# A change to a kernel

A Trainium2 kernel in Tile for eight cores. Each change is traced through the code before it is run; then its result is given, and at the end why.

## The inputs

From the reference program:

~~~python
kernel_name = 'mk_cond_seq_d2_seqx_r2_1871d7'
~~~

The reference program's inputs, by name, type and shape, before any split over the cores:

~~~text
x: bfloat16 [8, 512, 576]
cond_1152: bfloat16 [8, 576]
L0_cond_W_qkv: bfloat16 [576, 1728]
L0_cond_b_qkv: bfloat16 [1728]
L0_cond_W_proj: bfloat16 [576, 576]
L0_cond_b_proj: bfloat16 [576]
L0_cond_W_fc1: bfloat16 [576, 2304]
L0_cond_b_fc1: bfloat16 [2304]
L0_cond_W_fc2: bfloat16 [2304, 576]
L0_cond_b_fc2: bfloat16 [576]
L0_cond_W_ada: bfloat16 [576, 3456]
L0_cond_b_ada: bfloat16 [3456]
L1_cond_P: bfloat16 [576, 64]
L1_cond_W: bfloat16 [2016, 576]
L1_cond_b: bfloat16 [2016]
~~~

## The kernel

This version passes the check below. Parts that the changes do not touch are left out, as marked.

~~~python
import numpy as np
import concourse.bass as bass
from concourse import mybir
from concourse.libnrt import (
    PhysicalAddress,
    get_dma_mask_from_physical,
    logical_to_physical_core_id,
)
BF = mybir.dt.bfloat16
F32 = mybir.dt.float32
U32 = mybir.dt.uint32
ALU = mybir.AluOpType
ACT = mybir.ActivationFunctionType
L, C, H, D, FF, R = 512, 576, 16, 36, 2304, 64
NV = 2016
EPS = 1e-6
def input_shard_spec():
    return {
        "x": (("core_a", "core_b", "hbm"), None, None),
        "L1_cond_W": (("core_a", "core_b", "hbm"), None),
        "L1_cond_b": (("core_a", "core_b", "hbm"),),
    }
def _kw(j):
    return 128 if j < 4 else 64
def _kb(j):
    return 128 if j < 4 else 65
def kernel(tc, ins, outs):
    nc = tc.nc
    V, S, G, T = nc.vector, nc.scalar, nc.gpsimd, nc.tensor
# ... lines 30 to 40 left out
    TAGS = {"hT": "a", "x3T": "a", "Wqkv": "h", "W2": "h", "W1": "i", "gath2": "i", "qkd": "j", "gath0": "j",
            "WadaA": "k", "gath1": "k", "xh": "l", "xh2": "l", "x2pT": "l", "WLT": "lt", "mrow": "lt", "zr": "lt", "x3": "b", "oT": "b", "ob": "o2", "va": "o2"}
    ET = mybir.EngineType
    with (
# ... lines 45 to 50 left out
        tc.tile_pool(name="dr", bufs=1, space=bass.MemoryType.DRAM) as dp,
    ):
        def wt(shape, dt, name):
            return wp.tile(shape, dt, name=name, tag=TAGS.get(name, name))
        def halves(ap):
            return ap.rearrange("p (n c) -> p n c", n=2)
# ... lines 57 to 65 left out
        off_s = wt([64, 1], U32, "off_s")
        WadaA = wt([128, 5, 2 * C], BF, "WadaA")
        WadaS = wt([128, 5, 288], BF, "WadaS")
        Wqkv = wt([128, 5, 3 * C], BF, "Wqkv")
        Wpr = wt([128, 5, C], BF, "Wpr")
        b2b = wt([128, C], BF, "b2b")
        P = wt([128, 5, R], BF, "P")
        WL = wt([126, 2, C], BF, "WL")
        WLT = wt([128, 5, 252], BF, "WLT")
        def load_w(t, w, b, c0, c1, o, eng):
            n = c1 - c0
            eng.dma_start(out=t[:, 0:4, o:o + n], in_=w[0:512, c0:c1].rearrange("(k p) c -> p k c", p=128))
            eng.dma_start(out=t[0:64, 4, o:o + n], in_=w[512:576, c0:c1])
            eng.dma_start(out=t[64:65, 4, o:o + n], in_=b[c0:c1].rearrange("(o c) -> o c", o=1))
# ... lines 80 to 87 left out
        for k in range(0, 4, 2):
            nc.sync.dma_start(out=WadaA[:, k:k + 2, :], in_=wada[k * 128:(k + 2) * 128, 0:2 * C].rearrange("(k p) c -> p k c", p=128))
        nc.sync.dma_start(out=WadaA[0:64, 4, :], in_=wada[512:576, 0:2 * C])
        nc.sync.dma_start(out=WadaA[64:65, 4, :], in_=bada[0:2 * C].rearrange("(o c) -> o c", o=1))
        load_w(Wqkv, wqkv, bqkv, 0, C, 0, nc.sync)
        load_w(Wqkv, wqkv, bqkv, C, 2 * C, C, nc.sync)
# ... lines 94 to 112 left out
        def pad(name, n=1, bufs=2, dt=F32):
            if name not in pads:
                pads[name] = [0, []]
                for b in range(bufs):
                    t = wp.tile([128, n, 128], dt, name="%s_%d" % (name, b))
                    G.memset(t[:], 0.0)
                    pads[name][1].append(t)
            e = pads[name]
            e[0] += 1
            return e[1][e[0] % len(e[1])]
        for nm, n, bufs, dt in (("Gram", 1, 1, F32), ("Gramh", 1, 1, BF), ("Wh", 2, 2, BF), ("t1h", 1, 1, BF), ("cth", 1, 1, BF)):
            pad(nm, n, bufs, dt)
        PT = wt([128, 640], F32, "PT")
# ... lines 126 to 130 left out
        pcol = pb.tile([128, 5, 8], F32, name="pcol", tag="qr")
        V.memset(pcol[:, 4, :], 0.0)
        def dummy(n):
            for _ in range(n):
                wrm = pmm.tile([128, 512], F32, name="wrm", tag="mm")
                T.matmul(wrm[:, 0:256], lhsT=ones_b[:], rhs=ones_b[:, None, :].broadcast_to([128, 2, 128]), start=True, stop=True)
        CP = 640
# ... lines 138 to 140 left out
        def ln_stats(src, t0, nt, sl):
            for t in range(t0, t0 + nt):
                for g in range(2):
                    V.bn_stats(st[:, sl + t, g, :], src[:, t, g * 288:(g + 1) * 288])
                V.bn_aggr(mv[:, sl + t, :], st[:, sl + t, :, :])
                V.tensor_scalar(rs[:, sl + t:sl + t + 1], mv[:, sl + t, 1:2], EPS, None, ALU.add)
        def ln_rs(t0, nt, sl):
            a, b = sl + t0, sl + t0 + nt
            G.tensor_tensor(rs[:, a:b], rs[:, a:b], mhalf[:, 0:nt], ALU.pow)
        sm = wt([128, 8, 3], F32, "sm")
        def ln_stats_act(src, t, nt, sl):
            jka = s2.tile([128, C], BF, name="jka", bufs=1)
            i = sl + t
            S.activation(jka[:], src[:, t, :], ACT.Copy, accum_out=sm[:, i, 0:1])
            S.activation(sm[:, i, 1:2], sm[:, i, 0:1], ACT.Copy, scale=-1.0 / C)
            S.activation(jka[:], src[:, t, :], ACT.Square, bias=sm[:, i, 1:2], accum_out=sm[:, i, 2:3])
            S.activation(rs[:, i:i + 1], sm[:, i, 2:3], ACT.Copy, scale=1.0 / C, bias=EPS)
            S.activation(mv[:, i, 0:1], sm[:, i, 0:1], ACT.Copy, scale=1.0 / C)
        def ln_norm(dst, src, t0, nt, sl):
            for t in range(t0, t0 + nt):
                V.tensor_scalar(dst[:, t, :], src[:, t, :], mv[:, sl + t, 0:1], rs[:, sl + t:sl + t + 1], ALU.subtract, ALU.mult)
        ada = wt([128, 6, 5], F32, "ada")
        def mod_T(dst, src, t0, nt, s_sc, s_sh, j, two=False):
            w = _kw(j)
            pt = pa.tile([128, L], BF, name="ptr", tag="ss") if two else pmm.tile([128, L], BF, name="ptr", tag="mm")
            for t in range(nt):
                T.transpose(pt[0:w, t * 128:(t + 1) * 128], src[:, t0 + t, j * 128:j * 128 + w], idb)
            d_ = dst[0:w, j, t0 * 128:(t0 + nt) * 128]
            def evac(on_act):
                if on_act:
                    S.activation(d_, pt[0:w, 0:nt * 128], ACT.Identity, scale=ada[0:w, s_sc, j:j + 1], bias=ada[0:w, s_sh, j:j + 1])
                else:
                    V.tensor_scalar(d_, pt[0:w, 0:nt * 128], ada[0:w, s_sc, j:j + 1], ada[0:w, s_sh, j:j + 1], ALU.mult, ALU.add)
            return evac
        idb = conb[:, 0:128]
        idf = con[:, 0:128]
        id64 = con[0:64, 0:64]
        mSU = con[0:64, 128:192]
        mN = con[0:64, 192:256]
        xh = wt([128, 4, C], BF, "xh")
        def q(t, i=0):
            return t[0:64, i, 0:64]
        def mmq(out, lt, li, rt, ri):
            T.matmul(out, lhsT=lt[:, li, :], rhs=rt[:, ri, 0:64], start=True, stop=True)
        def psq(name, n=1):
            return pb.tile([128, n, 64], F32, name=name, tag="qr")
        U = wt([128, 5, 128], BF, "U")
        UT = wt([64, C], BF, "UT")
        UTs = wt([128, C], BF, "UTs")
        Gf = wt([128, C], BF, "Gf")
        Ar = wt([64, 64], F32, "Ar")
        jk = wt([64, 64], F32, "jk")
        gok = wt([128, 2], F32, "gok")
        G.memset(gok[:], 0.0)
        def qr_steps(NH=3, NF=2, NSW=9, NSH=5, LS=4):
            pG = psq("pG")
            for j in range(5):
                T.matmul(pG[0:64, 0], lhsT=P[0:_kw(j), j, :], rhs=P[0:_kw(j), j, :], start=(j == 0), stop=(j == 4))
            Gm = pad("Gram")
            V.tensor_copy(q(Gm), pG[0:64, 0])
            Gh = pad("Gramh")
            V.tensor_copy(q(Gh), q(Gm))
            dg = wt([64, 1], F32, "dg")
            V.tensor_tensor_reduce(out=jk[:], in0=q(Gm), in1=id64, scale=1.0, scalar=0.0, op0=ALU.mult, op1=ALU.add, accum_out=dg[:])
            G.tensor_tensor(dg[:], dg[:], mhalf[0:64, 0:1], ALU.pow)
            yield
            pt = pb.tile([64, 640], BF, name="ppt", tag="qr")
            for j in range(5):
                w = _kw(j)
                T.transpose(pt[:, j * 128:j * 128 + w], P[0:w, j, :], idb[0:w, 0:w])
            S.activation(PT[0:64, 0:C], pt[:, 0:C], ACT.Copy)
            Wb = pad("Wh")
            V.tensor_scalar(q(Wb, 0), id64, dg[:], None, ALU.mult)
            V.tensor_scalar(q(Wb, 1), id64, dg[:], None, ALU.mult)
            yield
            for it in range(NH + NF):
                h = "h" if it < NH else ""
                p1 = psq("p1")
                mmq(p1[:, 0], Gh if h else Gm, 0, Wb, 1)
                t1 = pad("t1" + h)
                V.tensor_copy(q(t1), p1[0:64, 0])
                yield
                p2 = psq("p2")
                mmq(p2[:, 0], Wb, 1, t1, 0)
                ct = pad("ct" + h)
                V.tensor_tensor(q(ct), p2[0:64, 0], mN, ALU.mult)
                if it == NH + NF - 1:
                    jg = wt([64, 64], F32, "jg")
                    V.scalar_tensor_tensor(jg[:], id64, -0.5, q(ct), ALU.mult, ALU.add)
                    gn = wt([64, 4], F32, "gn")
                    V.tensor_tensor_reduce(out=jg[:], in0=jg[:], in1=jg[:], scale=1.0, scalar=0.0, op0=ALU.mult, op1=ALU.add, accum_out=gn[:, 0:1])
                yield
                pw = psq("pw", 2)
                mmq(pw[:, 1], Wb, 0, ct, 0)
                Wn = pad("Wh" if it < NH - 1 else "Wb")
                mmq(pw[:, 0], ct, 0, Wb, 0)
                V.scalar_tensor_tensor(Wn[0:64, :, 0:64], Wb[0:64, :, 0:64], 1.5, pw[0:64], ALU.mult, ALU.subtract)
                Wb = Wn
                yield
            Q1 = wt([64, 2, 64], F32, "Q1")
            pu = psq("pu", 6)
            T.matmul(pu[:, 5], lhsT=Wb[:, 1, :], rhs=PT[:, 0:64], start=True, stop=True)
            for j in range(5):
                T.matmul(pu[:, j], lhsT=PT[:, j * 128:(j + 1) * 128], rhs=Wb[:, 1, 0:64], start=True, stop=True)
            V.tensor_copy(Q1[:], pu[0:64, 0:6:5, :])
            V.tensor_copy(U[:, :, 0:64], pu[:, 0:5, :])
            yield
            put = pb.tile([128, 640], BF, name="put", tag="qr")
            for j in range(5):
                T.transpose(put[:, j * 128:(j + 1) * 128], U[:, j, :], idb)
            V.tensor_copy(UT[:], put[0:64, 0:C])
            VV = Q1
            d0 = wt([64, 1], F32, "d0")
            V.tensor_tensor_reduce(out=jk[:], in0=Q1[:, 0, :], in1=id64, scale=1.0, scalar=0.0, op0=ALU.mult, op1=ALU.add, accum_out=d0[:])
            d = d0
            for it in range(NSW + 1):
                sg = qp.tile([64, 1], F32, name="sg")
                V.tensor_scalar(sg[:], d[:], 0.0, 2.0, ALU.is_ge, ALU.mult)
                if it == NSW:
                    V.tensor_scalar(sg[:], sg[:], -1.0, None, ALU.add)
                    G.tensor_tensor(gn[:, 1:2], d[:], dprev[:], ALU.subtract)
                    G.tensor_tensor(gn[:, 1:2], gn[:, 1:2], gn[:, 1:2], ALU.mult)
                    G.tensor_tensor(gn[:, 2:3], d[:], d[:], ALU.mult)
                    break
                u = qp.tile([64, 1], F32, name="u")
                V.scalar_tensor_tensor(u[:], sg[:], -1.0, d[:], ALU.add, ALU.add)
                h = "h" if it < NSH else ""
                Us, LT = pad("Us" + h), pad("LT" + h)
                V.reciprocal(u[:], u[:])
                V.scalar_tensor_tensor(q(Us), VV[:, 0, :], u[:], mSU, ALU.mult, ALU.mult)
                V.tensor_tensor(q(LT), VV[:, 1, :], mSU, ALU.mult)
                yield 1.6
                pv2 = psq("pv2", 2)
                mmq(pv2[:, 0], LT, 0, Us, 0)
                mmq(pv2[:, 1], Us, 0, LT, 0)
                dprev = d
                d = qp.tile([64, 1], F32, name="d")
                V.tensor_tensor_reduce(out=jk[:], in0=pv2[0:64, 0], in1=id64, scale=-1.0, scalar=d0[:], op0=ALU.mult, op1=ALU.add, accum_out=d[:])
                VV = qp.tile([64, 2, 64], F32, name="VV")
                V.tensor_tensor(VV[:], Q1[:], pv2[0:64], ALU.subtract)
            V.tensor_scalar(UTs[0:64, :], UT[:], sg[:], None, ALU.mult)
            Au = pad("t1")
            B, N, Zs = pad("Gram"), pad("ct"), pad("Us")
            EF = pad("Wb")
            N2 = pad("Us")
            SC = 2.0 ** -LS
            V.scalar_tensor_tensor(q(Au), Ar[:], SC, mSU, ALU.mult, ALU.mult)
            yield 1.2
            pAT = pb.tile([128, 128], F32, name="pAT", tag="qr")
            T.transpose(pAT[:], Au[:, 0, :], idf)
            V.tensor_tensor(q(B), q(Au), pAT[0:64, 0:64], ALU.subtract)
            yield 1.2
            pN = psq("pN")
            mmq(pN[:, 0], B, 0, B, 0)
            V.tensor_copy(q(N), pN[0:64, 0])
            yield 1.2
            pN2 = psq("pN2")
            mmq(pN2[:, 0], N, 0, N, 0)
            V.tensor_copy(q(N2), pN2[0:64, 0])
            V.tensor_tensor_reduce(out=jg[:], in0=q(N2), in1=q(N2), scale=1.0, scalar=0.0, op0=ALU.mult, op1=ALU.add, accum_out=gn[:, 3:4])
            G.tensor_scalar(gn[:, 0:1], gn[:, 0:1], 1e-6, None, ALU.is_le)
            G.tensor_scalar(gn[:, 1:2], gn[:, 1:2], 2.5e-11, None, ALU.is_le)
            G.tensor_scalar(gn[:, 2:3], gn[:, 2:3], 4e-10, None, ALU.is_ge)
            G.tensor_scalar(gn[:, 3:4], gn[:, 3:4], 0.0015, None, ALU.is_le)
            G.tensor_tensor(gn[:, 0:2], gn[:, 0:2], gn[:, 2:4], ALU.mult)
            G.tensor_tensor(gok[0:64, 1:2], gn[:, 0:1], gn[:, 1:2], ALU.mult)
            yield 1.2
            pN3 = psq("pN3")
            mmq(pN3[:, 0], N, 0, N2, 0)
            N3 = wt([64, 64], F32, "N3")
            V.tensor_copy(N3[:], pN3[0:64, 0])
            ev = wt([64, 64], F32, "ev")
            V.tensor_scalar(ev[:], N3[:], -1.0 / 720, None, ALU.mult)
            V.scalar_tensor_tensor(ev[:], q(N2), 1.0 / 24, ev[:], ALU.mult, ALU.add)
            V.scalar_tensor_tensor(ev[:], q(N), -0.5, ev[:], ALU.mult, ALU.add)
            V.scalar_tensor_tensor(q(Zs), N3[:], -1.0 / 5040, id64, ALU.mult, ALU.add)
            V.scalar_tensor_tensor(q(Zs), q(N2), 1.0 / 120, q(Zs), ALU.mult, ALU.add)
            V.scalar_tensor_tensor(q(Zs), q(N), -1.0 / 6, q(Zs), ALU.mult, ALU.add)
            yield 2.4
            pod = psq("pod")
            mmq(pod[:, 0], B, 0, Zs, 0)
            V.tensor_tensor(q(EF, 0), ev[:], pod[0:64, 0], ALU.subtract)
            V.tensor_tensor(q(EF, 1), ev[:], pod[0:64, 0], ALU.add)
            yield 1.2
            for it in range(LS):
                pe = psq("pe", 2)
                mmq(pe[:, 0], EF, 1, EF, 0)
                mmq(pe[:, 1], EF, 0, EF, 1)
                E2 = pad("Wb")
                V.scalar_tensor_tensor(E2[0:64, :, 0:64], EF[0:64, :, 0:64], 2.0, pe[0:64], ALU.mult, ALU.add)
                EF = E2
                yield 1.2
            Fs = pad("Gramh")
            V.tensor_copy(q(Fs), q(EF, 1))
            for n in range(2):
                cs = slice(n * 288, (n + 1) * 288)
                pg = pb.tile([128, 512], F32, name="pg", tag="qr")
                T.matmul(pg[:, 0:288], lhsT=Fs[:, 0, :], rhs=UTs[:, cs], start=True, stop=True)
                V.tensor_scalar(Gf[0:64, cs], pg[0:64, 0:288], sg[:], None, ALU.mult)
                yield 1.2
        qr_it = qr_steps()
        due = [0.0, 1.0]
        def qr(n=1):
            for _ in range(n):
                due[:] = [0.0, next(qr_it, None) or 0.7]
        def tick(us):
            due[0] += us
            if due[0] >= due[1]:
                qr()
        dummy(11)
        scT = wt([128, 5], BF, "scT")
        V.memset(scT[:], 1.0)
        scF = wt([128, 5, 8], F32, "scF")
        sce = wt([128, 5, 8], F32, "sce")
        scP = wt([128, 5, 2, 8], BF, "scP")
        for j in range(5):
            T.matmul(pcol[0:_kw(j), j, :], lhsT=call[:, j * 128:j * 128 + _kw(j)], rhs=idb[0:8, 0:8], start=True, stop=True)
        S.activation(sce[:], pcol[:], ACT.Exp, scale=-1.0)
        ln_stats_act(xt, 3, 1, 0)
        ln_stats(xt, 0, 1, 0)
        V.tensor_copy(con[:], conb[:])
        V.tensor_scalar(sce[:], sce[:], 1.0, None, ALU.add)
        V.reciprocal(sce[:], sce[:])
        V.tensor_tensor(scF[:], pcol[:], sce[:], ALU.mult)
        S.activation(scT[:, 0:4], scF[:, 0:4, bass.ds(pid, 1)].rearrange("p k o -> p (k o)"), ACT.Copy)
        S.activation(scT[0:64, 4:5], scF[0:64, 4, bass.ds(pid, 1)], ACT.Copy)
        ln_stats(xt, 1, 1, 0)
        ln_rs(0, 2, 0)
        ln_stats(xt, 2, 1, 0)
        ln_rs(2, 2, 0)
        ln_norm(xh, xt, 0, 4, 0)
        dummy(8)
        qr()
        dummy(13)
        G.tensor_copy(scP[:, :, 0, :], scF[:])
        G.tensor_tensor(scP[:, :, 1, :], scF[:], scP[:, :, 0, :], ALU.subtract)
        G.memset(scP[64:65, 4, 0, :], 1.0)
        G.memset(scP[64:65, 4, 1, :], 0.0)
        ptrs = [pa.tile([128, 4, 512], BF, name="ptr4", tag="ss"), pa.tile([128, 4, 512], BF, name="ptr4", tag="ss")]
        def x_tr(t):
            for j in range(5):
                w = _kw(j)
                T.transpose(ptrs[j % 2][0:w, j // 2, t * 128:(t + 1) * 128], xh[:, t, j * 128:j * 128 + w], idb)
        pda = pmm.tile([128, 2, 5], F32, name="pada", tag="mm")
        def pada(k):
            for s_ in range(2):
                for j in range(5):
                    w = _kw(j)
                    T.matmul(pda[0:w, s_, j:j + 1], lhsT=WadaA[0:_kb(k), k, s_ * C + j * 128:s_ * C + j * 128 + w],
                             rhs=scT[0:_kb(k), k:k + 1], start=False, stop=False)
        T.matmul(pda[:].rearrange("p s j -> p (s j)"), lhsT=ones_b[:], rhs=zb[:], start=True, stop=False)
        pada(0)
        pada(1)
        x_tr(0)
        x_tr(1)
        pada(2)
        x_tr(2)
        dummy(3)
        x_tr(3)
        pada(3)
        pada(4)
        T.matmul(pda[:].rearrange("p s j -> p (s j)"), lhsT=ones_b[:], rhs=zb[:], start=False, stop=True)
        dummy(5)
        due[0] = -1.5
        V.tensor_copy(ada[:, 0, :], pda[:, 0, :])
        V.tensor_scalar(ada[:, 1, :], pda[:, 1, :], 1.0, None, ALU.add)
        for j in range(5):
            w = _kw(j)
            if j % 2:
                S.activation(hT[0:w, j, :], ptrs[1][0:w, j // 2, :], ACT.Identity, scale=ada[0:w, 1, j:j + 1], bias=ada[0:w, 0, j:j + 1])
            else:
                V.tensor_scalar(hT[0:w, j, :], ptrs[0][0:w, j // 2, :], ada[0:w, 1, j:j + 1], ada[0:w, 0, j:j + 1], ALU.mult, ALU.add)
        for nm, n, bufs in (("Wb", 2, 2), ("t1", 1, 1), ("ct", 1, 1)):
            pad(nm, n, bufs)
        qkd = wt([128, 9, L], BF, "qkd")
        qkp = [wt([128, 8, L], BF, "qp"), wt([128, 8, L], BF, "kp")]
        nd = 0
        def qk_chunk(m, on_act):
            pq = pmm.tile([128, L], F32, name="pq", tag="mm")
            for k in range(5):
                T.matmul(pq[:], lhsT=Wqkv[0:_kb(k), k, m * 128:(m + 1) * 128], rhs=hT[0:_kb(k), k, :], start=(k == 0), stop=(k == 4))
                tick(0.3)
            if on_act:
                S.activation(qkd[:, m, :], pq[:], ACT.Copy)
            else:
                V.tensor_copy(qkd[:, m, :], pq[:])
            for sec in range(2):
                for h in range(H):
                    r0 = sec * C + 36 * h
                    a, b = max(r0, m * 128), min(r0 + 36, (m + 1) * 128)
                    if a < b:
                        p = 64 * (h % 2) + a - r0
                        eng = nc.sync if nonlocal_nd[0] % 3 else nc.gpsimd
                        nonlocal_nd[0] += 1
                        eng.dma_start(out=qkp[sec][p:p + b - a, h // 2, :], in_=qkd[a - m * 128:b - m * 128, m, :])
        nonlocal_nd = [0]
        va = wt([128, 4, H, 37], BF, "va")
        o = wt([128, 4, CP], BF, "o")
        def v_tile(t, n):
            pv = pmm.tile([128, 512], F32, name="pv", tag="mm")
            for k in range(5):
                T.matmul(pv[:, 0:288], lhsT=hT[0:_kb(k), k, t * 128:(t + 1) * 128],
                         rhs=Wqkv[0:_kb(k), k, 2 * C + n * 288:2 * C + (n + 1) * 288], start=(k == 0), stop=(k == 4))
            tick(0.7)
            V.tensor_copy(va[:, t, 8 * n:8 * n + 8, 0:36], pv[:, 0:288].rearrange("p (h d) -> p h d", d=36))
        qT, kT = qkp
        HQ = 256
        pTs = {}
        rcs = wt([128, 16, 2, 2, 1], F32, "rcs")
        rflat = rcs[:].rearrange("p u t e o -> p (u t e o)")
        def scores(u, dm=0):
            hf, hp = divmod(u, 8)
            q0 = hf * HQ
            pT = s2.tile([128, 2, 2, 2, HQ], BF, name="pT", bufs=5)
            pTs[u] = pT
            for kk in range(2):
                ps = pa.tile([128, 2, 2, HQ], F32, name="ps", tag="ss")
                for i in range(2):
                    kt = 2 * kk + i
                    for e in range(2):
                        T.matmul(ps[:, e, i, :], lhsT=kT[64 * e:64 * e + 36, hp, kt * 128:(kt + 1) * 128],
                                 rhs=qT[64 * e:64 * e + 36, hp, q0:q0 + HQ], start=True, stop=True)
                S.activation(pT[:, kk], ps[:], ACT.Exp, scale=1.0 / 6.0)
                if kk == 0:
                    dummy(dm)
            tick(0.6)
        def values(u, tk=True):
            hf, hp = divmod(u, 8)
            pT = pTs.pop(u)
            po = pmm.tile([128, 2, 2, 37], F32, name="po", tag="mm")
            for qt in range(2):
                for e in range(2):
                    for kt in range(4):
                        T.matmul(po[:, qt, e, :], lhsT=pT[:, kt // 2, e, kt % 2, qt * 128:(qt + 1) * 128],
                                 rhs=va[:, kt, 2 * hp + e, :], start=(kt == 0), stop=(kt == 3))
            if tk:
                tick(0.4)
            rc = rcs[:, u]
            V.reciprocal(rc, po[:, :, :, 36:37])
            V.tensor_tensor(o[:, 2 * hf:2 * hf + 2, hp * 72:(hp + 1) * 72].rearrange("p t (e d) -> p t e d", e=2),
                            po[:, :, :, 0:36], rc.broadcast_to([128, 2, 2, 36]), ALU.mult)
        vmy = wt([8, 252], F32, "vmy")
        amy = wt([8, 288], BF, "amy")
        vd = dp.tile([64 + 8 * NV + 64, 1], F32, name="vd")
        ad = dp.tile([8, 8, 288], BF, name="ad")
        vbody = vd[64:64 + 8 * NV, :].rearrange("(b r f) o -> b r (f o)", b=8, r=8)
        zz = wt([1, 64], F32, "zz")
        ga = wt([128, C], BF, "ga")
        gm = wt([128, C], BF, "gm")
        mrow_ = []
        def slice_w():
            for j0, j1 in ((0, 3), (3, 5)):
                pwl = pmm.tile([128, 3, 252], BF, name="pwl", tag="mm")
                for j in range(j0, j1):
                    for t in range(2):
                        T.transpose(pwl[0:_kw(j), j - j0, t * 126:(t + 1) * 126], WL[:, t, j * 128:j * 128 + _kw(j)], idb[0:126, 0:126])
                if j0 == 0:
                    V.tensor_copy(WLT[:, 0:3, :], pwl[:])
                else:
                    V.tensor_copy(WLT[:, 3, :], pwl[:, 0, :])
                    V.tensor_copy(WLT[0:64, 4, :], pwl[0:64, 1, :])
        def slice_a():
            pas = pmm.tile([8, 288], F32, name="pas", tag="mm")
            for k in range(5):
                T.matmul(pas[:], lhsT=scP[0:_kb(k), k, 0, :], rhs=WadaS[0:_kb(k), k, :], start=(k == 0), stop=(k == 4))
            V.tensor_copy(amy[:], pas[:])
        def slice_v():
            pvl = pmm.tile([128, 2, 16], F32, name="pvl", tag="mm")
            for t in range(2):
                for k in range(5):
                    T.matmul(pvl[0:126, t, :], lhsT=WLT[0:_kb(k), k, t * 126:(t + 1) * 126], rhs=scP[0:_kb(k), k, :, :], start=(k == 0), stop=(k == 4))
            vlo = wt([126, 2, 8], F32, "vlo")
            V.tensor_copy(vlo[:], pvl[0:126, :, 8:16])
            vsum = wt([126, 2, 8], F32, "vsum")
            V.tensor_tensor(vsum[:], pvl[0:126, :, 0:8], vlo[:], ALU.add)
            return vsum
        def slice_v2(vsum):
            pvt = pmm.tile([8, 256], F32, name="pvt", tag="mm")
            for t in range(2):
                T.transpose(pvt[:, t * 128:t * 128 + 126], vsum[:, t, :], idf[0:126, 0:126])
            V.tensor_copy(vmy[:].rearrange("p (t f) -> p t f", t=2), pvt[:].rearrange("p (t f) -> p t f", t=2)[:, :, 0:126])
            G.memset(zz[:], 0.0)
            nc.sync.dma_start(out=vd[0:64, :].rearrange("n o -> o n"), in_=zz[:])
            nc.sync.dma_start(out=vd[64 + 8 * NV:, :].rearrange("n o -> o n"), in_=zz[:])
            S.activation(off_s[:], off_a[:, bass.ds(pid, 1)], ACT.Copy)
            cvc = tc.collective(replica_groups=[list(range(8))], shared_outs=[vbody, ad[:]], sems=2)
            cv = cvc.__enter__()
            na = cv.remote_dma_broadcast_einops(ad[:], amy[:], remote_sem=cv.sems[1], repeat="R p f -> S p R f")
            nv = cv.remote_dma_broadcast_einops(vbody, vmy[:], remote_sem=cv.sems[0], repeat="R p f -> S p R f")
            def done():
                cv.wait_inc(cv.sems[1], na, acquire=[ad[:]])
                cv.wait_inc(cv.sems[0], nv, acquire=[vbody])
                cvc.__exit__(None, None, None)
            cv_done.append(done)
        cv_done = []
        def rows_in():
            cv_done[0]()
            mrow = wt([15, 128], BF, "mrow")
            G.memset(mrow[:], 0.0)
            mrow_.append(mrow)
            adr = ad[bass.ds(pid_sp, 1), :, :].rearrange("b r f -> b (r f)")
            amr = adr[:, C:4 * C].rearrange("o (s c) -> o s c", s=3)
            for s_ in range(3):
                nc.sync.dma_start(out=mrow[4 * s_:4 * s_ + 4, :], in_=amr[0, s_, 0:512].rearrange("(j p) -> j p", p=128))
            nc.sync.dma_start(out=mrow[12:15, 0:64], in_=amr[0, :, 512:576])
            nc.sync.dma_start(out=ga[:], in_=adr[:, 0:C].broadcast_to([128, C]))
            nc.sync.dma_start(out=gm[:], in_=adr[:, 3 * C:4 * C].broadcast_to([128, C]))
            nc.sync.dma_start(out=b2b[:], in_=ins["L0_cond_b_fc2"].rearrange("(o c) -> o c", o=1).broadcast_to([128, C]))
            G.indirect_dma_start(out=Ar[:], out_offset=None, in_=vd[:, :],
                                 in_offset=bass.IndirectOffsetOnAxis(ap=off_s[:, 0:1], axis=0))
        def scale_wpr(k):
            G.tensor_tensor(Wpr[0:_kb(k), k, :], Wpr[0:_kb(k), k, :], ga[0:_kb(k), :], ALU.mult)
        def mlp_cols():
            mrow = mrow_[0]
            pmc = pmm.tile([128, 15], BF, name="pmc", tag="mm")
            T.transpose(pmc[:], mrow[:], idb[0:15, 0:15])
            V.tensor_copy(ada[:, 3:6, 0:4], pmc[:, 0:12].rearrange("p (s j) -> p s j", s=3))
            V.tensor_copy(ada[:, 3:6, 4], pmc[:, 12:15])
            G.tensor_scalar(ada[:, 4, :], ada[:, 4, :], 1.0, None, ALU.add)
        qk_chunk(0, True)
        G.memset(U[:], 0.0)
        for nm, dt in (("Ush", BF), ("LTh", BF), ("Us", F32), ("LT", F32)):
            pad(nm, 1, 2, dt)
        qk_chunk(4, False)
        qk_chunk(5, True)
        slice_a()
        qk_chunk(1, False)
        slice_w()
        qk_chunk(6, True)
        scores(0)
        vsum = slice_v()
        v_tile(0, 0)
        scores(8)
        slice_v2(vsum)
        qk_chunk(2, False)
        scores(1)
        G.memset(va[:, :, :, 36:37], 1.0)
        v_tile(1, 0)
        v_tile(2, 0)
        scores(9)
        v_tile(3, 0)
        qk_chunk(7, False)
        scores(2)
        values(0)
        values(8)
        scores(10)
        qk_chunk(3, True)
        G.memset(UTs[64:128, :], 0.0)
        G.memset(Gf[64:128, :], 0.0)
# ... lines 590 to 631 left out
        def o_tr(t, on_act):
            pt = pmm.tile([128, 5, 128], BF, name="pot", tag="mm")
            for j in range(5):
                T.transpose(pt[:, j, :], o[:, t, j * 128:(j + 1) * 128], idb)
            if on_act:
                S.activation(oT[:, t], pt[:], ACT.Copy)
            else:
                V.tensor_copy(oT[:, t], pt[:])
        def proj(t, ns=(0, 1)):
            for n in ns:
                cs = slice(n * 288, (n + 1) * 288)
                pp = pmm.tile([128, 512], F32, name="pp", tag="mm")
                for k in range(5):
                    T.matmul(pp[:, 0:288], lhsT=oT[0:_kb(k), t, k, :], rhs=Wpr[0:_kb(k), k, cs],
                             start=(k == 0), stop=(k == 4))
                V.tensor_tensor(x2[:, t, cs], pp[:, 0:288], xt[:, t, cs], ALU.add)
        def x2b(t0, t1):
            for t in range(t0, t1):
                G.tensor_tensor(x2p[:, t, :], x2[:, t, :], b2b[:], ALU.add)
# ... lines 651 to 684 left out
        def fc1(hf, m):
            a, b = hf * HQ, (hf + 1) * HQ
            p1 = pmm.tile([128, 2, HQ], F32, name="pf1", tag="mm")
            for i in range(2):
                for k in range(5):
                    T.matmul(p1[:, i, :], lhsT=W1[0:_kb(k), k, (m + i) * 128:(m + i + 1) * 128], rhs=h2T[0:_kb(k), k, a:b],
                             start=(k == 0), stop=(k == 4))
            tick(1.3)
            S.activation(gT[:, m:m + 2, a:b], p1[:], ACT.Gelu_apprx_tanh)
        def modt_b(j0, j1):
            for j in range(j0, j1):
                mod_T(h2T, xh2, 2, 2, 4, 3, j)(False)
        after = {2: lambda: ln_norm(xh2, x2, 2, 2, 4), 8: lambda: modt_b(0, 1), 10: lambda: modt_b(1, 2), 12: lambda: modt_b(2, 3), 14: lambda: modt_b(3, 5)}
# ... lines 698 to 702 left out
        def guard_a():
            G.tensor_scalar(rok[:, 0], rflat, 1e-15, None, ALU.is_ge)
            G.tensor_scalar(rok[:, 1], rflat, 1e15, None, ALU.is_le)
        def guard_b():
            V.tensor_tensor_reduce(out=rok[:, 0], in0=rok[:, 0], in1=rok[:, 1], scale=1.0, scalar=0.0, op0=ALU.mult, op1=ALU.add, accum_out=gok[:, 0:1])
            pfl = pb.tile([1, 2], F32, name="pfl", tag="qr")
            T.matmul(pfl[:], lhsT=ones_f[:], rhs=gok[:], start=True, stop=True)
            fl = wt([1, 2], F32, "fl")
            V.tensor_copy(fl[:], pfl[:])
            V.tensor_tensor(fl[:, 0:1], fl[:, 0:1], fl[:, 1:2], ALU.add)
            V.tensor_scalar(flag[:], fl[:, 0:1], 128 * 64 + 63.5, None, ALU.is_lt)
# ... lines 714 to 717 left out
        def careful_qr():
            Gm, t1, ct, Wb = (pads[n][1][0] for n in ("Gram", "t1", "ct", "Wb"))
            pG = psq("pG")
            for j in range(5):
                T.matmul(pG[0:64, 0], lhsT=P[0:_kw(j), j, :], rhs=P[0:_kw(j), j, :], start=(j == 0), stop=(j == 4))
            V.tensor_copy(q(Gm), pG[0:64, 0])
            dg = wt([64, 1], F32, "dg")
# ... lines 725 to 729 left out
            with tc.For_i(0, 40):
# ... lines 731 to 739 left out
                pwt = pb.tile([128, 128], F32, name="pwt", tag="qr")
# ... lines 741 to 749 left out
            put = pb.tile([128, 640], BF, name="put", tag="qr")
            for j in range(5):
                T.transpose(put[:, j * 128:(j + 1) * 128], U[:, j, :], idb)
            V.tensor_copy(UT[:], put[0:64, 0:C])
            d = wt([64, 2], F32, "d0")
            sg = wt([64, 2], F32, "sgc")
            VV = qp.tile([64, 2, 64], F32, name="VV")
# ... lines 757 to 774 left out
            EF = Wb
            V.scalar_tensor_tensor(q(t1), Ar[:], 2.0 ** -10, mSU, ALU.mult, ALU.mult)
            pAT = pb.tile([128, 128], F32, name="pAT", tag="qr")
            T.transpose(pAT[:], t1[:, 0, :], idf)
            B, N = Gm, ct
# ... lines 780 to 801 left out
            for n in range(2):
                cs = slice(n * 288, (n + 1) * 288)
                pg = pb.tile([128, 512], F32, name="pg", tag="qr")
                T.matmul(pg[:, 0:288], lhsT=Fs[:, 0, :], rhs=UTs[:, cs], start=True, stop=True)
                V.tensor_scalar(Gf[0:64, cs], pg[0:64, 0:288], sg[:, 0:1], None, ALU.mult)
        def flat(ap):
            return ap.rearrange("p o c -> p (o c)")
        def attention_max():
            with tc.For_i(0, 8) as hp:
                with tc.For_i(0, 4) as t:
                    kq = s2.tile([128, 4, 512], BF, name="pT", bufs=5)
# ... lines 813 to 816 left out
                    for e in range(2):
                        pr = slice(64 * e, 64 * e + 36)
                        ps = pmm.tile([128, L], F32, name="psm", tag="mm")
                        T.matmul(ps[:], lhsT=kq[pr, 1, 0:128], rhs=kq[pr, 0, :], start=True, stop=True)
                        mx = s2.tile([128, 2], F32, name="mx")
                        V.tensor_reduce(out=mx[:, 0:1], in_=ps[:], axis=mybir.AxisListType.X, op=ALU.max)
                        V.tensor_scalar(mx[:, 1:2], mx[:, 0:1], -1.0 / 6.0, None, ALU.mult)
                        px_ = s2.tile([128, 4, 512], BF, name="pT", bufs=5)
                        S.activation(px_[:, 0, :], ps[:], ACT.Exp, scale=1.0 / 6.0, bias=mx[:, 1:2])
                        pt = pmm.tile([128, 4, 128], BF, name="ptm", tag="mm")
                        for k in range(4):
                            T.transpose(pt[:, k, :], px_[:, 0, k * 128:(k + 1) * 128], idb)
                        V.tensor_copy(px_[:, 1, :], pt[:].rearrange("p k q -> p (k q)"))
                        po = pmm.tile([128, 37], F32, name="pom", tag="mm")
# ... lines 831 to 834 left out
        def careful_mlp():
            with tc.For_i(0, 4) as t:
                pt = pmm.tile([128, 5, 128], BF, name="pot", tag="mm")
                for j in range(5):
                    T.transpose(pt[:, j, :], flat(o[:, bass.ds(t, 1), j * 128:(j + 1) * 128]), idb)
                V.tensor_copy(oT[:, 0], pt[:])
                for n in range(2):
                    cs = slice(n * 288, (n + 1) * 288)
                    pp = pmm.tile([128, 512], F32, name="pp", tag="mm")
                    for k in range(5):
                        T.matmul(pp[:, 0:288], lhsT=oT[0:_kb(k), 0, k, :], rhs=Wpr[0:_kb(k), k, cs], start=(k == 0), stop=(k == 4))
                    V.tensor_tensor(flat(x2[:, bass.ds(t, 1), cs]), pp[:, 0:288], flat(xt[:, bass.ds(t, 1), cs]), ALU.add)
            for t in range(4):
# ... lines 848 to 851 left out
            with tc.For_i(0, 4) as t:
                pt = pmm.tile([128, 5, 128], BF, name="pot", tag="mm")
                for j in range(5):
                    w = _kw(j)
                    T.transpose(pt[0:w, j, :], flat(xh2[:, bass.ds(t, 1), j * 128:j * 128 + w]), idb)
                for j in range(5):
                    w = _kw(j)
                    V.tensor_scalar(h2T[0:w, j, bass.ds(t * 128, 128)], pt[0:w, j, :], ada[0:w, 4, j:j + 1], ada[0:w, 3, j:j + 1], ALU.mult, ALU.add)
            with tc.For_i(0, 18) as m:
                p1 = pmm.tile([128, L], F32, name="pf1", tag="mm")
                for k in range(5):
                    T.matmul(p1[:], lhsT=W1[0:_kb(k), k, bass.ds(m * 128, 128)], rhs=h2T[0:_kb(k), k, :], start=(k == 0), stop=(k == 4))
                S.activation(flat(gT[:, bass.ds(m, 1), :]), p1[:], ACT.Gelu_apprx_tanh)
        pfs = {}
        def fc2_mm(t, n, mid=None):
            if (t, n) not in pfs:
                pfs[t, n] = pa.tile([128, 512], F32, name="pf2", tag="ss")
            for k in range(18):
                T.matmul(pfs[t, n][:, 0:288], lhsT=gT[:, k, t * 128:(t + 1) * 128], rhs=W2[:, k, n * 288:(n + 1) * 288], start=(k == 0), stop=(k == 17))
                if mid and k in mid:
                    mid[k]()
# ... lines 873 to 893 left out
        def fc2(t, n, mid=None):
            fc2_mm(t, n, mid)
            fc2_ev(t, n)
        def fc2_ev(t, n):
            cs = slice(n * 288, (n + 1) * 288)
            V.tensor_tensor(x3[:, t, cs], pfs[t, n][:, 0:288], gm[:, cs], ALU.mult)
            V.tensor_tensor(x3[:, t, cs], x3[:, t, cs], x2p[:, t, cs], ALU.add)
        def rot_a1(t):
            pt = pmm.tile([128, 2, 128], BF, name="px", tag="mm")
            for j in range(2):
                T.transpose(pt[:, j, :], x3[:, t, j * 128:(j + 1) * 128], idb)
            S.activation(x3T[:, t, 0:2], pt[:], ACT.Copy)
        def rot_a2(t):
            pt = pmm.tile([128, 3, 128], BF, name="px", tag="mm")
            for j in range(2, 5):
                T.transpose(pt[:, j - 2, :], x3[:, t, j * 128:(j + 1) * 128], idb)
            S.activation(x3T[:, t, 2:5], pt[:], ACT.Copy)
        def rot_a(t):
            pt = pmm.tile([128, 5, 128], BF, name="px", tag="mm")
            for j in range(5):
                T.transpose(pt[:, j, :], x3[:, t, j * 128:(j + 1) * 128], idb)
            S.activation(x3T[:, t], pt[:], ACT.Copy)
        def rot_b(t):
            pz = pmm.tile([128, 128], F32, name="pz", tag="mm")
            for j in range(5):
                T.matmul(pz[:], lhsT=U[:, j, :], rhs=x3T[:, t, j, :], start=(j == 0), stop=(j == 4))
            V.tensor_copy(zT[:, t, :], pz[:])
        def rot_c(t):
            for n in range(2):
                cs = slice(n * 288, (n + 1) * 288)
                pr = pmm.tile([128, 512], F32, name="pr", tag="mm")
                T.matmul(pr[:, 0:288], lhsT=zT[:, t, :], rhs=Gf[:, cs], start=True, stop=True)
                V.tensor_tensor(ob[:, t, cs], pr[:, 0:288], x3[:, t, cs], ALU.add)
# ... lines 927 to 929 left out
        G.memset(zr[:, 128:384], 0.0)
        G.tensor_copy(zr[:, 0:128], idb)
        G.memset(x3T[64:128, 3:4, 4, :], 0.0)
        def x2p_T(t):
            pt = pmm.tile([128, 5, 128], BF, name="px", tag="mm")
            for j in range(5):
                T.transpose(pt[0:_kw(j), j, :], x2p[:, t, j * 128:j * 128 + _kw(j)], idb)
            S.activation(x2pT[:, t - 3, 0:4], pt[:, 0:4], ACT.Copy)
            S.activation(x2pT[0:64, t - 3, 4], pt[0:64, 4], ACT.Copy)
        def fc2_T(t, a, n, mid):
            ts_ = slice(t * 128 + a, t * 128 + a + n)
            i = 0
            for j in range(5):
                w = _kw(j)
                pf = pa.tile([128, 128], F32, name="pft", tag="ss")
                d_ = pf[0:w, 0:n]
# ... lines 946 to 951 left out
        def rot_T(t, a, n, dst):
# ... lines 953 to 955 left out
            def ident(p, j):
                c0 = j * 128 - parts[p][0]
                T.matmul(prs[p][0:n, c0:c0 + _kw(j)], lhsT=x3T[:, t, j, sl], rhs=idb[:, 0:_kw(j)], start=False, stop=False)
            def first():
                pz = pmm.tile([128, 128], F32, name="pz", tag="mm")
                prs.extend(pmm.tile([128, 512], F32, name="pr", tag="mm") for _ in parts)
                def zmm(j):
                    T.matmul(pz[:, 0:n], lhsT=U[:, j, :], rhs=x3T[:, t, j, sl], start=(j == 0), stop=(j == 4))
                def opened(p):
                    T.matmul(prs[p][0:n, 0:parts[p][1]], lhsT=x3T[:, t, parts[p][2], sl], rhs=zr[:, 0:parts[p][1]], start=True, stop=False)
# ... lines 966 to 973 left out
            def second():
                for p, (c0, w, j0, j1) in enumerate(parts):
                    T.matmul(prs[p][0:n, 0:w], lhsT=zT[:, t, sl], rhs=Gf[:, c0:c0 + w], start=False, stop=True)
                    if p == 0:
                        S.activation(dst[:, c0:c0 + w], prs[p][0:n, 0:w], ACT.Copy)
                    else:
                        V.tensor_copy(dst[:, c0:c0 + w], prs[p][0:n, 0:w])
            return first, second
# ... lines 982 to 987 left out
        def send(cc, t):
            k0, nk, src_, gt = pieces[t]
            for arm in tc.SwitchCoreId([ET.Pool, ET.SP]):
                rank = arm.logical % 8
                root = logical_to_physical_core_id(arm.logical - rank, arm.node_id_4, trn_type="TRN2")
                if rank == 0:
# ... lines 994 to 1001 left out
                    nc.sync.dma_start(out=out[1:8, k0:k0 + nk, :].rearrange("b p c -> p b c"), in_=gt)
                else:
                    pa_ = PhysicalAddress.from_phys(root, node_id=arm.node_id_4)
                    cc.remote_dma(gt[:, rank - 1, :], src_, remote_sem=cc.sems[t],
# ... lines 1006 to 1026 left out
~~~

## The check

Each version is built for the chip and then run in the instruction-level simulator with its race detector on. The run must end, and the outputs must be finite and agree with the reference within bounds. A version can fail by a data race, a semaphore race, a deadlock, NaN or inf, wrong values, a read of memory that it has not written, or a refusal by the build. The simulator fills memory that was never written with NaN and refuses most reads of bytes that still belong to an earlier tile. Tile gives a tile its slot at its first write; tiles of one tag take their slots in the order in which the code first writes them, while other ready work may be reordered; a deadlock over slots is found when the kernel is built. The race detector takes semaphore waits and drains, with what follows from them, as order. Queue order serves between TensorE's matmuls and transposes, except in the row-tile case below; on another engine it does not order a compute instruction's write after an earlier compute instruction's read, whatever the distance. It also counts as data races, when nothing orders them, two engines on one PSUM bank and 32-partition quadrant, reads included; two matmuls from different row tiles of one tiling mode into one bank and quadrant; and two Pool instructions in which different Q7 cores both read or both write the same 16 partitions, the cores being counted from each operand's start partition. A wait on an engine's compute instruction covers its earlier compute instructions. Most reads of SBUF or PSUM bytes last written under another tensor's name are refused, padding included.

## Change 1, to the kernel above

~~~diff
--- before.py
+++ after.py
@@ -379,14 +379,16 @@
         ptrs = [pa.tile([128, 4, 512], BF, name="ptr4", tag="ss"), pa.tile([128, 4, 512], BF, name="ptr4", tag="ss")]
         def x_tr(t):
             for j in range(5):
-                w = _kw(j)
-                T.transpose(ptrs[j % 2][0:w, j // 2, t * 128:(t + 1) * 128], xh[:, t, j * 128:j * 128 + w], idb)
+                w = 64 if (t, j) == (3, 4) else 128
+                T.transpose(ptrs[j % 2][0:w, j // 2, t * 128:(t + 1) * 128], xhf[:, t * C + j * 128:t * C + j * 128 + w], idb)
         pda = pmm.tile([128, 2, 5], F32, name="pada", tag="mm")
+        wadaf = WadaA[:].rearrange("p k c -> p (k c)")
+        xhf = xh[:].rearrange("p t c -> p (t c)")
         def pada(k):
             for s_ in range(2):
                 for j in range(5):
-                    w = _kw(j)
-                    T.matmul(pda[0:w, s_, j:j + 1], lhsT=WadaA[0:_kb(k), k, s_ * C + j * 128:s_ * C + j * 128 + w],
+                    w = 64 if s_ == 1 and j == 4 and k > 2 else 128
+                    T.matmul(pda[0:w, s_, j:j + 1], lhsT=wadaf[0:_kb(k), k * 2 * C + s_ * C + j * 128:k * 2 * C + s_ * C + j * 128 + w],
                              rhs=scT[0:_kb(k), k:k + 1], start=False, stop=False)
         T.matmul(pda[:].rearrange("p s j -> p (s j)"), lhsT=ones_b[:], rhs=zb[:], start=True, stop=False)
         pada(0)
~~~

### Trace

1. The diff, hunk by hunk.
- `x_tr`: width becomes `64 if (t, j) == (3, 4) else 128`. The source is the flat view `xhf`, columns t*576 + j*128 onward. The destination is `ptrs[j % 2][0:w, j // 2, ...]`, tag "ss".
- New views: `wadaf` over `WadaA` (128 x 5760) and `xhf` over `xh` (128 x 2304). No new tile, pool tag or semaphore.
- `pada`: width becomes 128 except for s_=1, j=4, k>2. lhsT comes from `wadaf`. The output is `pda[0:w, s_, j:j+1]`, tag "mm".

2. Name order: `x_tr` closes over `xhf`, which is bound after the `def`. The first call, `x_tr(0)`, stands after `pada(1)`, so after both bindings. `xh` and `WadaA` are written earlier in the code, so both views refer to tiles that already hold data. The merged dimensions are adjacent and contiguous, so each view has one unit-step free dimension and partitions stay in dim 0.

3. Does `xhf` run past the end or read unwritten columns?
- t=0, j=0: 0:128.
- t=0, j=4: 512:640, which is `xh[:, 0, 512:576]` then `xh[:, 1, 0:64]`.
- t=1, j=4: 1088:1216, and t=2, j=4: 1664:1792, both reaching into the next t.
- t=3, j=3: 2112:2240. t=3, j=4: 2240:2304 with w=64, ending exactly at 4*576.

`ln_norm(xh, xt, 0, 4, 0)` writes every t and all 576 columns before the first transpose in code, so the dependency on t+1 is on an earlier write and cannot form a cycle.

4. What becomes of the wider transposes? For j=4 the output is `ptrs[0][0:128, 2, ...]`, bf16 with a 128-wide even run. Rows 0:64 carry the same columns 512:576 as before, and rows 64:128 get the first 64 features of the next token block. For t=3, rows 64:128 stay unwritten in that column range. Is that gap read? The evacuation for j=4 takes `ptrs[0][0:w, j // 2, :]` with `w = _kw(4)` = 64, so neither the extra nor the missing rows are read. Each `ptrs` tile is 4*512*2 = 4096 bytes, two banks; slot 2 is the start of its second bank, and a 128-column run stays inside it. The readers in the hT loop need `ada`, hence the closing `pda` matmul, which is behind all transposes on TensorE. That leaves no collision.

5. `pada` index ranges, with row width 1152.
- s_=0, j=4: k*1152+512 to k*1152+640, inside the same k, crossing only into the s_=1 columns. For k=4 this is 5120:5248 on rows 0:65; the two DMAs into `WadaA[0:64, 4, :]` and `WadaA[64:65, 4, :]` write those rows over the full 2*C.
- s_=1, j=4, k=0: 1088:1216, taking 64 columns from k=1. For k=1: 2240:2368, from k=2. For k=2: 3392:3520, from k=3. All use 128 rows, and the pair loop `for k in range(0, 4, 2)` fills rows 0:128 of k=0..3.
- k=3 would reach rows 65:128 of k=4, which those printed DMAs do not fill, and k=4 would pass 5760. Both take w=64: 4544:4608 and 5696:5760.

6. Does `pada(1)` read k=2 too early? It now needs the second pair DMA sooner than before. The overlap of the flat read with that DMA's destination gives it a wait, and the DMA is issued earlier and does not depend on `pada`. It costs time at most.

7. PSUM accumulation. The opener with `zb` and `start=True` writes all 10 columns on 128 partitions. So `pda[64:128, :, 4]` starts from that opener's product, and the added matmuls accumulate with `start=False`. The closing matmul also covers everything. At s_=1, j=4 the output is 128 partitions for k=0..2 and 64 for k=3, 4; rows 0:64 still receive all five k. The Trainium skill's PSUM page says a matmul without first_mm adds where the bit is set; the narrower later write has the output `pda[0:64, ...]`, so it leaves rows 64:128 alone. K is 128 or 65, so the matmuls share one row tile. Transposes clear bits in their own banks, and live tiles do not share a bank with `pda`.

8. Who sees the garbage rows? `V.tensor_copy(ada[:, 0, :], pda[:, 0, :])` and the add for slot 1 copy them into `ada[64:128, 0:2, 4]`. They are finite sums of loaded weights times `scT`, whose rows 64:128 of column 4 are 1.0 and lie outside K=65. Both hT branches for these slots slice `0:w`, 64 rows at j=4, so `hT[64:65, 4, :]` is untouched. `mod_T` and the printed careful_mlp loop use slots 3 and 4, filled separately; part of careful_mlp is left out.

9. Forecast: no fault found. The riskiest new access is the k=3 spill at s_=1, j=4 into partly unwritten k=4 rows, closed by `k > 2` in the width; the end of `xh` is closed by `(t, j) == (3, 4)`. The useful values are unchanged, so a pass is expected.

Verdict before the run: it passes the check (chance of passing: 95 in 100).

### Result

The version passed the check.

## Why change 1 passed

A near version read memory that it had not written, or went out of bounds:

~~~text
concourse.bass_interp.WorkerFailure: Worker process crashed during simulation: 1 (exit code 1), 2 (exit code 1), 3 (exit code 1), 4 (exit code 1), 5 (exit code 1), 6 (exit code 1), 7 (exit code 1), 8 (exit code 1)
Worker 1 raised RuntimeError: Attempt to read data for sbuf tensor WadaA_124 (id: 12) accessed memory that's partially uninitialized
(The other workers' errors are in this exception's `raised`, and on stderr.)
~~~

From that version to this one:

~~~diff
--- before.py
+++ after.py
@@ -388,5 +388,5 @@
             for s_ in range(2):
                 for j in range(5):
-                    w = 64 if (s_, j, k) == (1, 4, 4) else 128
+                    w = 64 if s_ == 1 and j == 4 and k > 2 else 128
                     T.matmul(pda[0:w, s_, j:j + 1], lhsT=wadaf[0:_kb(k), k * 2 * C + s_ * C + j * 128:k * 2 * C + s_ * C + j * 128 + w],
                              rhs=scT[0:_kb(k), k:k + 1], start=False, stop=False)
~~~

The easiest place to break was `pada` with s_=1, j=4. Flattened, `WadaA` has 1152 columns per k, so a 128-wide read there starts at k*1152+1088 and takes its last 64 columns from k+1. For k=0, 1 and 2 that is 1088:1216, 2240:2368 and 3392:3520. The spill lies in k=1, 2 and 3, and the pair DMAs fill all 128 rows of those.

For k=3 the read would be 4544:4672, whose columns 4608:4672 belong to k=4. The printed DMAs fill only rows 0:64 and 64:65 of k=4, while `_kb(3)` is 128, so rows 65:128 would be read unwritten. The line `w = 64 if s_ == 1 and j == 4 and k > 2 else 128` cuts it to 4544:4608, and for k=4 to 5696:5760, the end of the view.

The near version narrowed only `(1, 4, 4)`. Its message names `WadaA_124` as "partially uninitialized"; the two versions differ only in the width of this k=3 matmul, so that is the read. The rule is the check's own, confirmed by that message: the bytes that a matmul operand such as this one covers must be written before they are read.

In `x_tr` the same end is kept by `(t, j) == (3, 4)`, stopping at 2304. The extra output rows 64:128 of j=4 stay in `ptrs` for `x_tr` and reach `ada` for `pada`, but the hT loop slices both `0:w` with w=64 there, so hT does not use them.

On a chip. No chip run of this version is shown, and a pass in the simulator leaves that open.

The trace in hindsight. The forecast was right. Step 5 decided it: it worked out the k=3 spill into rows 65:128 of k=4 and the w=64 that prevents it, and step 9 named the `k > 2` behind that width, which is what the near version's run shows.

Step 8 is false where it says of `scT` that "rows 64:128 of column 4 are 1.0 and lie outside K=65". Those rows are 1.0, but K=65 covers rows 0:65, so row 64, which multiplies the bias row, is inside; rows 65:128 are outside. The conclusion that the sums are finite stands.

The pass settles in the simulator that the wider accumulation leaves the useful rows right, as step 7 argued. Part of `careful_mlp` is left out, and step 8 said so.

To carry over. When a matmul operand is widened through a flattened view so that it spills into the next block, compare the partition rows it reads with the rows written in that next block, for each index, and not only the end of the view.
